# Selective state-space mixer with grouped RMS norm and Sinkhorn-mixed residual streams

A Trainium2 kernel in raw Bass, and a series of changes to it. Each change is traced through the code, then its result is given.

Each call of `mixer_block` handles one half of the tokens and walks eight head groups, each in 20 slots of projection, convolution and gating. A `Plan` gives, for each of the group's eight units, the slots at which its decay rows are loaded, exponentiated, weighed and multiplied, and its entries from slot 20 on run during the next group's step or in `drain`. TensorE writes the projections, transposes and products to PSUM banks; ScalarE computes activations, exponentials and squares; VectorE does the convolution and elementwise work; GpSimd does gating and the reciprocal square root; SP issues most of the loads and stores. Counting semaphores order the engines, with waits computed from the group and unit number. `output_block` then projects the stored result in several passes and combines it with the residual streams.

## The inputs

The reference program's inputs, by name, type and shape:

~~~text
L0_attn_hidden_states: float32 [4, 512, 1024]
L0_attn_in_proj_w: float32 [10304, 1024]
L0_attn_conv_weight: float32 [6144, 4]
L0_attn_conv_bias: float32 [6144]
L0_attn_dt_bias: float32 [64]
L0_attn_A_log: float32 [64]
L0_attn_D: float32 [64]
L0_attn_norm_weight: float32 [4096]
L0_attn_out_proj_w: float32 [1024, 4096]
L0_ffn_W_res: float32 [16, 1024]
L0_ffn_W_pre: float32 [4, 1024]
L0_ffn_W_post: float32 [4, 1024]
L0_ffn_H_res_base: float32 [4, 4]
L0_ffn_H_pre_base: float32 [4]
L0_ffn_H_post_base: float32 [4]
L0_ffn_gate: float32 [1]
L0_ffn_W_branch: float32 [256, 256]
~~~

## The kernel

This version passes the check below. Parts that the changes do not touch are left out, as marked.

~~~python
from contextlib import ExitStack
import concourse.bass as bass
from concourse import mybir
F32 = mybir.dt.float32
F32R = mybir.dt.float32r
ALU = mybir.AluOpType
ACT = mybir.ActivationFunctionType
AX = mybir.AxisListType
P = 128
TOKENS, DM = 2048, 1024
SEQ = 512
HALF = 1024
HALVES = TOKENS // HALF
SEQS = HALF // SEQ
NT = HALF // P
CHUNKS = SEQ // P
KT = DM // P
HEADS, HD, GROUPS = 64, 64, 8
HPG = HEADS // GROUPS
GC = HPG * HD
XT = GC // P
INNER = HEADS * HD
CONV_TILES = XT + 2
TILES = CONV_TILES + XT
SLOTS = TILES * SEQS
CONV_SLOTS = CONV_TILES * SEQS
GATE_SLOTS = XT * SEQS
OT = INNER // P
STREAMS, CW = 4, 256
SMALL = HEADS + STREAMS * STREAMS + 2 * STREAMS
LN_EPS, NORM_EPS, RMS_EPS = 1e-5, 1e-5, 1.1920929e-07
TAU = 0.1
SINKHORN = 50
LOG_ZERO = -110.0
def need(eng, sem, value):
    if isinstance(value, int) and value <= 0:
        return
    eng.wait_ge(sem, value)
WIDTH = [SEQ - k * P for k in range(CHUNKS)]
OFFSET = [sum(WIDTH[:k]) for k in range(CHUNKS)]
SPAN = sum(WIDTH)
UNITS = XT * SEQS
RING = 3
RING_USES = [len(range(b, UNITS, RING)) for b in range(RING)]
ORDER = [XT, XT + 1] + list(range(XT)) + list(range(CONV_TILES, TILES))
class Core:
    def __init__(self, nc, ctx, dram):
        self.nc, self.dram = nc, dram
        self.phase_sems = []
        def sb(name, shape, dt=F32):
            return ctx.enter_context(nc.sbuf_tensor(name, shape, dt))
        self.bank = [ctx.enter_context(nc.psum_tensor(f"bank{i}", [P, 512], F32)) for i in range(8)]
        self.ident = sb("ident", [P, P])
        self.mask = sb("mask", [P, SEQ])
        self.neg_half = sb("neg_half", [P, NT])
        self.mean = sb("mean", [P, 2 * NT])
        self.rstd = sb("rstd", [P, 2 * NT])
        self.res_logits = sb("res_logits", [P, 2 * NT, STREAMS * STREAMS])
        self.h_post = sb("h_post", [P, 2 * NT, STREAMS])
        self.gate_value = sb("gate_value", [P, 1])
    def semaphore(self, name):
        self.phase_sems.append(self.nc.alloc_semaphore(name=name))
        return self.phase_sems[-1]
# ... lines 64 to 68 left out
def prefetch_x(sp, d, mix, half, loaded):
    for t in range(XT):
        sp.dma_start(mix.xbc[:, t, :], d["x"][half * NT + t]).then_inc(loaded, 16)
class Mixer:
    def __init__(self, nc, ctx):
        def sb(name, shape, dt=F32):
            return ctx.enter_context(nc.sbuf_tensor(name, shape, dt))
        self.conv_w = sb("conv_w", [P, GROUPS, CONV_TILES, 5])
        self.norm_w = sb("norm_w", [P, GROUPS, XT])
        self.d_ch = sb("d_ch", [P, OT])
        self.a_neg = sb("a_neg", [P, HEADS])
        self.x_hi = sb("x_hi", [P, KT, HALF], F32R)
        self.x_lo = sb("x_lo", [P, KT, HALF], F32R)
        self.xbc = sb("xbc", [P, CONV_TILES, HALF])
        self.dt = sb("dt", [P, NT, HEADS])
        self.cum = sb("cum", [P, NT, HEADS])
        self.dec = sb("dec", [P, NT, HEADS])
class Plan:
    def __init__(self, cb, load, mult, gate_from):
        self.cb, self.bc = cb, [s + 1 for s in cb]
        self.load, self.mult = load, mult
        self.exp = [s - 3 + h for s in mult for h in range(2)]
        self.turn = [s - 2 for s in mult]
        self.attn = [s - 1 for s in mult]
        self.square = [s + 1 for s in mult]
        self.gate = [max(s + 1, gate_from + 1 + u) for u, s in enumerate(mult)]
        self.norm = [s + 2 for s in mult[-SEQS:]]
        self.var = [s + 3 for s in mult[-SEQS:]]
        self.rc = [s + 4 for s in mult[-SEQS:]]
        self.rb = [s + 5 for s in mult[-SEQS:]]
        self.scale = [s + 6 for s in mult[-SEQS:]]
        self.store = [s + 7 for s in mult[-SEQS:]]
def due(table, s):
    return [i for i, at in enumerate(table) if at == s]
FIRST = Plan(cb=[9, 10], load=[9, 10, 12, 14, 15, 17, 19, 20], mult=[13, 14, 16, 18, 19, 21, 23, 24],
             gate_from=CONV_SLOTS)
LATER = Plan(cb=[4, 6], load=[4, 5, 7, 10, 12, 14, 16, 18], mult=[9, 11, 13, 15, 17, 19, 21, 23],
             gate_from=CONV_SLOTS)
DRAIN = max(LATER.store) + 1
FILL = {2 * NT - 5: (0, 4), 2 * NT: (4, KT)}
EARLY_TURN = 4
def mixer_block(nc, core, mix, half):
    d = core.dram
    bank_proj = core.bank[0:2]
    bank_tr = core.bank[2]
    bank_y = core.bank[5:7]
    cb_out = [core.bank[3][:, 0:WIDTH[0]], core.bank[4][:, 0:WIDTH[1]], core.bank[7][:, 0:WIDTH[2]],
              core.bank[4][:, WIDTH[1]:WIDTH[1] + WIDTH[3]]]
    bank_small = core.bank[2:4]
    bank_cum, bank_tot, bank_branch, bank_mixed = core.bank[3], core.bank[4], core.bank[6], core.bank[2]
    bank_hm = [core.bank[5], core.bank[7], core.bank[3]]
    with ExitStack() as ctx:
        def sb(name, shape, dt=F32):
            return ctx.enter_context(nc.sbuf_tensor(f"{name}_{half}", shape, dt))
        def sem(name):
            return core.semaphore(f"{name}_{half}")
# ... lines 125 to 145 left out
        def flat(t):
            return t[:, :, :].rearrange("p a b -> p (a b)")
        def by_head(ap):
            return ap.rearrange("p (t h) -> p t h", h=HEADS)
# ... lines 150 to 166 left out
        LG = SMALL - HEADS
# ... lines 168 to 185 left out
        branch_done, branch_copied = sem("branch_done"), sem("branch_copied")
        branch_stored = [sem("branch_stored0"), sem("branch_stored1")]
        w_loaded = [sem("w_loaded0"), sem("w_loaded1")]
        w_hi_done, w_split = sem("w_hi_done"), sem("w_split")
        proj_done, conv_taken, gate_taken = sem("proj_done"), sem("conv_taken"), sem("gate_taken")
        tap_done, conv_step, tanh_done, silu_done = sem("tap_done"), sem("conv_step"), sem("tanh_done"), sem("silu_done")
        gate_done = sem("gate_done")
        cum_loaded = [sem(f"cum_loaded{i}") for i in range(RING)]
        fall_done, exp_done, cb_done, bc_done = sem("fall_done"), sem("exp_done"), sem("cb_done"), sem("bc_done")
        x_turned, dtx_done, attn_done, multiplied = sem("x_turned"), sem("dtx_done"), sem("attn_done"), sem("multiplied")
        y_done, squared, added, gated = sem("y_done"), sem("squared"), sem("added"), sem("gated")
        normed, var_done, rstd_done, scaled = sem("normed"), sem("var_done"), sem("nrstd_done"), sem("scaled")
        rstd_stored = [sem(f"rstd_stored{q}") for q in range(SEQS)]
        rstd_loaded = [sem(f"rstd_loaded{q}") for q in range(SEQS)]
        stored = [sem(f"stored{q}") for q in range(SEQS)]
        x_ahead = sem("x_ahead")
        params_loaded, masks, params_done, a_exp = sem("params_loaded"), sem("masks"), sem("params_done"), sem("a_exp")
        first_half = half == 0
        x_here = 16 if first_half else 0
        tap_ready = sem("tap_ready")
        block = ctx.enter_context(nc.Block())
        ADDS = UNITS - SEQS
        def groups(eng, step):
            step(0, FIRST, None, False)
            step(1, LATER, FIRST, False)
            with eng.Fori(2, GROUPS - 1) as g:
                step(g, LATER, LATER, False)
            step(GROUPS - 1, LATER, LATER, True)
        def open_groups(g, s, plan, before):
            return ([(g - 1, before, s + SLOTS)] if before else []) + [(g, plan, s)]
        def drain(piece):
            for s in range(SLOTS, DRAIN):
                piece(GROUPS - 1, LATER, s)
        def toks(q, k):
            return slice(q * SEQ + k * P, q * SEQ + (k + 1) * P)
        @block.sync
        def _(sp):
            w_tiles = d["w_in"].rearrange("g m p k c -> (g m) p k c")
            def load_w(g, m):
                n = TILES * g + m
                need(sp, w_split, n - 1)
                sp.dma_start(w_raw[:, m % 2, :, :], w_tiles[TILES * g + ORDER[m]]).then_inc(w_loaded[m % 2], 16)
            def load_bx(t):
                if t >= 2:
                    sp.wait_ge(mix_step, 3 * (t - 1))
                else:
                    sp.wait_ge(small_copied, 2)
                sp.dma_start(bx[t % 2], d["x"][half * NT + t]).then_inc(bx_loaded[t % 2], 16)
            def load_cum(g, u, first):
                c, q = divmod(u, SEQS)
                if first and u < RING:
                    sp.wait_ge(cum_stored, 16)
                    if u == 1:
                        sp.wait_ge(summed, 2)
                    if u == 2:
                        sp.wait_ge(mix_turned, NT)
                elif u >= RING:
                    sp.wait_ge(multiplied, UNITS * g + u - RING + 1)
                else:
                    sp.wait_ge(multiplied, UNITS * (g - 1) + max(range(u, UNITS, RING)) + 1)
                sp.dma_start(attn[u % RING][:, :, :],
                             d["cum"][half, q, bass.ds(g * HPG + 2 * c, 2), :].partition_broadcast(P)
                             ).then_inc(cum_loaded[u % RING], 16)
            def piece(g, plan, s):
                for u in due(plan.load, s):
                    load_cum(g, u, plan is FIRST)
                for q in due(plan.rc, s):
                    sp.wait_ge(rstd_done, SEQS * g + q + 1)
                    sp.dma_start(d["rc"][q].rearrange("(p k) -> p k", k=CHUNKS), rstd[:, q, :]).then_inc(rstd_stored[q], 16)
                for q in due(plan.rb, s):
                    sp.wait_ge(rstd_stored[q], 16 * (g + 1))
                    sp.dma_start(rstd_b[:, q, :], d["rc"][q].partition_broadcast(P)).then_inc(rstd_loaded[q], 16)
                for q in due(plan.store, s):
                    sp.wait_ge(scaled, SEQS * g + q + 1)
                    sp.dma_start(d["y"][half, bass.ds(g * XT, XT), :, q * SEQ:(q + 1) * SEQ].rearrange("k p i -> p k i"),
                                 gate[:, :, q * SEQ:(q + 1) * SEQ]).then_inc(stored[q], 16)
            def step(g, plan, before, last):
                for s in range(SLOTS):
                    if plan is FIRST and s < NT:
                        load_bx(s)
                    if s % 2 == 0:
                        ahead = s // 2 + 3
                        if ahead < TILES:
                            load_w(g, ahead)
                        elif not last:
                            load_w(g + 1, ahead - TILES)
                    for group in open_groups(g, s, plan, before):
                        piece(*group)
            def load_x(t):
                sp.wait_ge(turned, 2 * (t - XT) + 2)
                sp.dma_start(xt[:, t % XT, :], d["x"][half * NT + t]).then_inc(x_loaded[t % XT], 16)
# ... lines 277 to 280 left out
            if first_half:
                sp.dma_start(mix.conv_w[:, :, :, :], d["conv_w"]).then_inc(params_loaded, 16)
                sp.dma_start(mix.norm_w[:, :, :], d["norm_w"]).then_inc(params_loaded, 16)
                sp.dma_start(d_heads, d["D"].partition_broadcast(P)).then_inc(params_loaded, 16)
                sp.dma_start(mix.a_neg[:, :], d["A_log"].partition_broadcast(P)).then_inc(params_loaded, 16)
                sp.dma_start(core.gate_value[:, :], d["gate"].partition_broadcast(P)).then_inc(params_loaded, 16)
            load_w(0, 0)
            load_w(0, 1)
            for t in range(XT, NT):
                load_x(t)
            sp.dma_start(dt_bias, d["dt_bias"].partition_broadcast(P)).then_inc(rows_loaded, 16)
            sp.dma_start(base, d["base"].partition_broadcast(P)).then_inc(rows_loaded, 16)
            sp.dma_start(w_branch, d["w_branch"]).then_inc(branch_w_loaded, 16)
            load_w(0, 2)
            groups(sp, step)
            drain(piece)
            if half + 1 < HALVES:
                sp.wait_ge(y_done, UNITS * GROUPS)
                prefetch_x(sp, d, mix, half + 1, x_ahead)
                sp.wait_ge(x_ahead, 16 * XT)
            for q in range(SEQS):
                sp.wait_ge(stored[q], 16 * GROUPS)
            for i in range(2):
                sp.wait_ge(branch_stored[i], 16 * NT // 2)
            sp.wait_ge(cum_stored, 16)
            for q in range(SEQS):
                sp.wait_ge(rstd_stored[q], 16 * GROUPS)
        @block.gpsimd
        def _(pool):
            def gate_y(g, u):
                c, q = divmod(u, SEQS)
                part = gate[:, c, q * SEQ:(q + 1) * SEQ]
                pool.wait_ge(y_done, UNITS * g + u + 1)
                pool.wait_ge(gate_done, GATE_SLOTS * g + u + 1)
                pool.tensor_tensor(part, part, y[:, u % 2, :], ALU.mult).then_inc(gated, 1)
            def add_square(g, u):
                q = u % SEQS
                n = ADDS * g + u - SEQS
                pool.wait_ge(squared, UNITS * g + u + 1)
                if u >= 2 * SEQS:
                    pool.wait_ge(added, n - 1)
                pool.tensor_tensor(sums[:, q, :], sums[:, q, :], sq[:, :], ALU.add).then_inc(added, 1)
            def rstd_of(g, q):
                pool.wait_ge(var_done, SEQS * g + q + 1)
                need(pool, rstd_stored[q], 16 * g)
                pool.tensor_tensor(rstd[:, q, :], var_eps[:, q, :], core.neg_half[:, 0:CHUNKS],
                                   ALU.pow).then_inc(rstd_done, 1)
            def scale(g, q):
                part = gate[:, :, q * SEQ:(q + 1) * SEQ]
                pool.wait_ge(rstd_loaded[q], 16 * (g + 1))
                pool.wait_ge(gated, UNITS * g + UNITS - SEQS + q + 1)
                pool.tensor_tensor(part, part, rstd_b[:, q, :].unsqueeze(1).to_broadcast([P, XT, SEQ]),
                                   ALU.mult).then_inc(scaled, 1)
            def piece(g, plan, s):
                for u in due(plan.square, s):
                    if u >= SEQS:
                        add_square(g, u)
                for u in due(plan.gate, s):
                    gate_y(g, u)
                for q in due(plan.var, s):
                    rstd_of(g, q)
                for q in due(plan.scale, s):
                    scale(g, q)
# ... lines 344 to 352 left out
            def front():
                for t in range(NT):
                    col = core.rstd[:, half * NT + t:half * NT + t + 1]
                    pool.wait_ge(aggr_done, t + 1)
                    pool.tensor_scalar(lv[:, t:t + 1], mv[:, t, 1:2], LN_EPS, None, ALU.add).then_inc(lv_done, 1)
                    pool.wait_ge(lv_done, t + 1)
                    pool.tensor_tensor(col, lv[:, t:t + 1], core.neg_half[:, 0:1], ALU.pow).then_inc(ln_rstd_done, 1)
# ... lines 360 to 367 left out
                pool.wait_ge(rms_step, 2)
                pool.tensor_scalar(rms[:, :], rms[:, :], RMS_EPS, None, ALU.add).then_inc(rms_step, 1)
                pool.wait_ge(rms_step, 3)
                pool.tensor_tensor(rms[:, :], rms[:, :], core.neg_half[:, :], ALU.pow).then_inc(rms_step, 1)
            def mix_streams(t):
# ... lines 373 to 382 left out
                pool.tensor_tensor(mixed[t % 2], bx[t % 2][:, 0:CW], bx[t % 2][:, CW:2 * CW], ALU.add).then_inc(mix_step, 1)
            def step(g, plan, before, last):
                if plan is FIRST:
                    for t in range(NT):
                        mix_streams(t)
                for s in range(SLOTS):
                    for group in open_groups(g, s, plan, before):
                        piece(*group)
# ... lines 391 to 396 left out
        def _(act):
            def split_hi(g, m):
                n = TILES * g + m
                act.wait_ge(w_loaded[m % 2], 16 * ((TILES // 2) * g + m // 2 + 1))
                need(act, proj_done, SLOTS * g + 2 * (m - 1))
                act.activation(w_hi[m % 2][:, :, :], w_raw[:, m % 2, :, :], ACT.Copy).then_inc(w_hi_done, 1)
            def split_next_hi(g, s, last):
                if s % 2 == 0:
# ... lines 405 to 409 left out
            def tap(g, s):
# ... lines 411 to 414 left out
                act.activation(acc[:, s % 2, :], bank_proj[s % 2][:, :], ACT.Identity,
                               bias=tap_par[:, m, 1:2], scale=tap_par[:, m, 0:1]).then_inc(tap_done, 1)
            def tap_params(g):
                act.activation(tap_par[:, :, :], mix.conv_w[:, g, :, 3:5], ACT.Copy).then_inc(tap_ready, 1)
            def tanh(g, s):
                act.wait_ge(conv_taken, CONV_SLOTS * g + s + 1)
                act.activation(th[:, s % 2, :], acc[:, s % 2, :], ACT.Tanh).then_inc(tanh_done, 1)
            def gate_in(g, s):
# ... lines 423 to 425 left out
                if v < 2:
                    act.wait_ge(silu_done, CONV_SLOTS * g + s - 1)
                    need(act, stored[q], 16 * g)
                else:
                    act.wait_ge(gate_done, GATE_SLOTS * g + v - 1)
                act.activation(th[:, s % 2, :], bank_proj[s % 2][:, :], ACT.Tanh, scale=0.5).then_inc(tanh_done, 1)
                act.activation(gate[:, t, q * SEQ:(q + 1) * SEQ], bank_proj[s % 2][:, :], ACT.Identity,
                               scale=mix.norm_w[:, g, t:t + 1]).then_inc(gate_taken, 1)
            def exps(g, u, h):
                c, q = divmod(u, SEQS)
                tile = attn[u % RING][:, h, :]
                head = bass.ds(g * HPG + 2 * c + h, 1)
                if h == 0:
                    act.wait_ge(cum_loaded[u % RING], 16 * (RING_USES[u % RING] * g + u // RING + 1))
                for k in range(CHUNKS):
                    part = tile[:, OFFSET[k]:OFFSET[k] + P]
                    op = act.activation(part, part, ACT.Relu, bias=mix.cum[:, CHUNKS * q + k, head], scale=-1.0)
                op.then_inc(fall_done, 1)
                for k in range(CHUNKS - 1):
                    part = tile[:, OFFSET[k] + P:OFFSET[k] + WIDTH[k]]
                    act.activation(part, part, ACT.Exp, bias=mix.dec[:, CHUNKS * q + k, head])
                act.wait_ge(fall_done, 2 * UNITS * g + 2 * u + h + 1)
                near = tile[:, 0:2 * WIDTH[0]].rearrange("p (a b) -> p a b", b=WIDTH[0])[:, :, 0:P]
                act.activation(near, near, ACT.Exp, scale=-1.0)
                step = WIDTH[2]
                near = tile[:, OFFSET[2] - P:OFFSET[2] - P + 2 * step].rearrange("p (a b) -> p a b", b=step)[:, :, P:step]
                op = act.activation(near, near, ACT.Exp, scale=-1.0)
                if h == 1:
                    op.then_inc(exp_done, 1)
            def square(g, u):
                c, q = divmod(u, SEQS)
                act.wait_ge(y_done, UNITS * g + u + 1)
                if c == 0:
                    need(act, normed, SEQS * (g - 1) + q + 1)
                    out = sums[:, q, :]
                else:
                    need(act, added, ADDS * g + u - SEQS)
                    out = sq[:, :]
                act.activation(out, y[:, u % 2, :], ACT.Square, scale=GC ** -0.5).then_inc(squared, 1)
            def piece(g, plan, s):
                for i in due(plan.exp, s):
                    exps(g, i // 2, i % 2)
                for u in due(plan.square, s):
                    square(g, u)
            def high(n):
                t, h = divmod(n, 2)
                act.wait_ge(turned, n + 1)
                act.activation(mix.x_hi[:, 4 * h:4 * h + 4, t * P:(t + 1) * P],
                               core.bank[2 + n % 4][:, :].rearrange("p (k c) -> p k c", c=P), ACT.Copy).then_inc(hi_done, 1)
            def early(s):
                if s == 2:
# ... lines 477 to 480 left out
                    act.wait_ge(soft_step, 1)
                    act.activation(soft, soft, ACT.Exp, scale=-1.0).then_inc(soft_step, 1)
                    act.wait_ge(soft_step, 2)
                    act.activation(soft, soft, ACT.Ln, bias=1.0).then_inc(soft_step, 1)
# ... lines 485 to 506 left out
                if 0 <= t < NT:
                    act.wait_ge(mix_turned, t + 1)
                    need(act, branch_done, t - 1)
                    act.activation(mixed_t[t % 2], bank_mixed[:, 0:CW], ACT.Copy).then_inc(mix_copied, 1)
            def step(g, plan, before, last):
                for s in range(SLOTS):
                    if plan is FIRST:
                        early(s)
                    split_next_hi(g, s, last)
                    if s < CONV_SLOTS:
                        tap(g, s)
                        if s:
                            tanh(g, s - 1)
                    else:
                        if s == CONV_SLOTS:
                            tanh(g, s - 1)
                        gate_in(g, s)
                        if s == CONV_SLOTS and not last:
                            tap_params(g + 1)
                    for group in open_groups(g, s, plan, before):
                        piece(*group)
# ... lines 528 to 547 left out
        def _(dve):
            def split_lo(g, m):
                dve.wait_ge(w_hi_done, TILES * g + m + 1)
                need(dve, proj_done, SLOTS * g + 2 * (m - 1))
                dve.tensor_tensor(w_lo[m % 2][:, :, :], w_raw[:, m % 2, :, :], w_hi[m % 2][:, :, :].bitcast(F32),
                                  ALU.subtract).then_inc(w_split, 1)
# ... lines 554 to 560 left out
            def conv(g, s):
                m = ORDER[s // 2]
                dve.wait_ge(tap_done, CONV_SLOTS * g + s + 1)
                for back in (1, 2, 3):
                    if back > 1:
                        dve.wait_ge(conv_step, 2 * (CONV_SLOTS * g + s) + back - 1)
                    dve.scalar_tensor_tensor(acc[:, s % 2, back:], bank_proj[s % 2][:, 0:SEQ - back],
                                             mix.conv_w[:, g, m, 3 - back:4 - back], acc[:, s % 2, back:],
# ... lines 569 to 600 left out
            def times_dt(g, u):
# ... lines 602 to 605 left out
                dve.tensor_tensor(dtx[:, u % 2, :, :].rearrange("p k (h c) -> p k h c", c=HD),
                                  bank_tr[:, :].rearrange("p (k h c) -> p k h c", h=2, c=HD),
                                  steps.unsqueeze(3).to_broadcast([P, CHUNKS, 2, HD]), ALU.mult).then_inc(dtx_done, 1)
            def finish_y(g, u, first):
                c, q = divmod(u, SEQS)
# ... lines 611 to 619 left out
            def variance(g, q):
                dve.wait_ge(normed, SEQS * g + q + 1)
                need(dve, rstd_done, SEQS * (g - 1) + q + 1)
                dve.tensor_scalar(var_eps[:, q, :], bank_y[q][:, 0:CHUNKS],
                                  NORM_EPS, None, ALU.add).then_inc(var_done, 1)
            def piece_ahead(g, plan, s):
                for u in due(plan.attn, s):
                    weigh(g, u)
            def piece(g, plan, s):
                for q in due(plan.bc, s):
                    masked(g, q, plan is FIRST)
                for u in due(plan.turn, s):
                    times_dt(g, u)
                for u in due(plan.mult, s):
                    finish_y(g, u, plan is FIRST)
                for q in due(plan.var, s):
                    variance(g, q)
# ... lines 637 to 643 left out
            def front():
                for t in range(NT):
# ... lines 646 to 663 left out
                    if t == 4 and first_half:
                        dve.wait_ge(params_loaded, 80)
                        dve.tensor_scalar(mix.conv_w[:, :, :, :], mix.conv_w[:, :, :, :], 0.5, None, ALU.mult).then_inc(params_done, 1)
                        dve.tensor_scalar(mix.norm_w[:, :, :], mix.norm_w[:, :, :], 0.5, None, ALU.mult).then_inc(params_done, 1)
                        dve.wait_ge(a_exp, 1)
                        dve.tensor_scalar(mix.a_neg[:, :], mix.a_neg[:, :], -1.0, None, ALU.mult).then_inc(params_done, 1)
                        by_pair = d_heads.rearrange("p (n two) -> p n two", two=2)
                        for i in range(2):
# ... lines 672 to 678 left out
            def over_tiles(row, n):
                return row.unsqueeze(1).to_broadcast([P, NT // 2, n])
            def early(s):
                if s == 1:
# ... lines 683 to 699 left out
                    dve.tensor_copy(core.res_logits[:, half * NT:(half + 1) * NT, :], logits[:, :, 0:STREAMS * STREAMS])
                    dve.tensor_reduce(sm_max, two, AX.X, ALU.max).then_inc(lg_step, 1)
                    dve.wait_ge(lg_step, 4)
                    dve.tensor_tensor(sm, two, sm_max.unsqueeze(3).to_broadcast([P, NT, 2, STREAMS]),
                                      ALU.subtract).then_inc(lg_step, 2)
                if s == 2:
                    dve.wait_ge(z_done, 2)
                    dve.tensor_scalar(mix.dt[:, :, :], z, 0.0, None, ALU.max).then_inc(dt_step, 1)
                    dve.wait_ge(lg_exp, 1)
                    dve.tensor_reduce(sm_sum, sm, AX.X, ALU.add).then_inc(lg_step, 1)
# ... lines 710 to 716 left out
                if s == 3:
# ... lines 718 to 723 left out
                    dve.wait_ge(dt_step, 3)
                    dve.tensor_scalar(decays, decays, LOG_ZERO, None, ALU.max).then_inc(dt_step, 1)
                if s == 6:
                    tot = bank_tot[:, :].rearrange("p (q k h) -> p q k h", q=SEQS, h=HEADS)
# ... lines 728 to 737 left out
                if 0 <= t < NT:
                    dve.wait_ge(bx_loaded[t % 2], 16 * (t // 2 + 1))
                    dve.tensor_scalar(bx[t % 2], bx[t % 2], mv[:, t, 0:1],
                                      core.rstd[:, half * NT + t:half * NT + t + 1],
                                      ALU.subtract, ALU.mult).then_inc(bx_done, 1)
            def step(g, plan, before, last):
                for s in range(SLOTS):
                    split_next_lo(g, s, last)
                    for group in open_groups(g, s, plan, before):
                        piece_ahead(*group)
                    if plan is FIRST:
                        early(s)
                    if s < CONV_SLOTS:
                        conv(g, s)
                        if s:
                            silu(g, s - 1)
                    else:
                        if s == CONV_SLOTS:
                            silu(g, s - 1)
                        gate_silu(g, s)
                    for group in open_groups(g, s, plan, before):
                        piece(*group)
            def last_piece(g, plan, s):
                piece_ahead(g, plan, s)
                piece(g, plan, s)
# ... lines 763 to 766 left out
        def _(pe):
            def project(g, s, part=(0, KT)):
                m, q = divmod(s, SEQS)
                pe.wait_ge(w_split, TILES * g + m + 1)
                if s < 2:
                    need(pe, gate_taken, GATE_SLOTS * (g - 1) + GATE_SLOTS - 1 + s)
                elif s < CONV_SLOTS + 2:
                    pe.wait_ge(conv_taken, CONV_SLOTS * g + s - 1)
                else:
                    pe.wait_ge(gate_taken, GATE_SLOTS * g + s - CONV_SLOTS - 1)
                out = bank_proj[s % 2][:, :]
                for k in range(*part):
# ... lines 779 to 783 left out
                if part[1] == KT:
                    mm.then_inc(proj_done, 1)
            def scores(g, q):
                pe.wait_ge(silu_done, CONV_SLOTS * g + SEQS + q + 1)
                need(pe, bc_done, SEQS * g + q)
                need(pe, cum_hm_copied, 3 * SEQS)
                for k in range(CHUNKS):
                    mm = pe.matmul(cb_out[k], xbc[:, XT, toks(q, k)], xbc[:, XT + 1, q * SEQ + k * P:(q + 1) * SEQ],
                                   start=True, stop=True)
                mm.then_inc(cb_done, 1)
            def turn_x(g, u, first):
                c, q = divmod(u, SEQS)
                pe.wait_ge(silu_done, CONV_SLOTS * g + 2 * SEQS + u + 1)
                need(pe, dtx_done, UNITS * g + u)
                if first and u == 0:
                    pe.wait_ge(mix_copied, NT)
                for k in range(CHUNKS):
                    mm = pe.transpose(bank_tr[:, k * P:(k + 1) * P], xbc[:, c, toks(q, k)], core.ident[:, :])
                mm.then_inc(x_turned, 1)
            def mult(g, u, first):
                pe.wait_ge(attn_done, UNITS * g + u + 1)
                pe.wait_ge(dtx_done, UNITS * g + u + 1)
                need(pe, y_done, UNITS * g + u - 1)
                if u < SEQS:
                    need(pe, var_done, SEQS * (g - 1) + u + 1)
                if first and u == 1:
                    pe.wait_ge(branch_copied, NT)
                for k in range(CHUNKS):
                    for h in range(2):
                        mm = pe.matmul(bank_y[u % 2][h * HD:(h + 1) * HD, k * P:SEQ], dtx[:, u % 2, k, h * HD:(h + 1) * HD],
                                       attn[u % RING][:, h, OFFSET[k]:OFFSET[k] + WIDTH[k]],
                                       start=(k == 0), stop=(k == CHUNKS - 1))
                mm.then_inc(multiplied, 1)
            def channel_sums(g, q):
                pe.wait_ge(added, ADDS * g + ADDS - SEQS + q + 1)
                by_phase = sums[:, q, :].rearrange("p (i k) -> p k i", k=CHUNKS)
                for k in range(CHUNKS):
                    mm = pe.matmul(bank_y[q][:, k:k + 1], by_phase[:, k, :], one, start=True, stop=True)
                mm.then_inc(normed, 1)
            def piece(g, plan, s):
                for q in due(plan.cb, s):
                    scores(g, q)
                for u in due(plan.turn, s):
                    turn_x(g, u, plan is FIRST)
                for u in due(plan.mult, s):
                    mult(g, u, plan is FIRST)
                for q in due(plan.norm, s):
                    channel_sums(g, q)
            def front():
                pair = 2 * P
                def small_products(n):
# ... lines 835 to 838 left out
                    for k in range(KT):
                        pe.matmul(out, small_hi[:, k, :], mix.x_hi[:, k, toks], start=(k == 0), stop=False)
                        pe.matmul(out, small_hi[:, k, :], mix.x_lo[:, k, toks], start=False, stop=False)
                        mm = pe.matmul(out, small_lo[:, k, :], mix.x_hi[:, k, toks], start=False, stop=(k == KT - 1))
                    mm.then_inc(small_done, 1)
                if first_half:
                    pe.wait_ge(masks, 5)
                for n in range(2 * NT):
# ... lines 847 to 849 left out
                    for k in range(4):
                        mm = pe.transpose(core.bank[2 + n % 4][:, k * P:(k + 1) * P],
                                          xt[:, t % XT, (4 * h + k) * P:(4 * h + k + 1) * P], core.ident[:, :])
                    mm.then_inc(turned, 1)
                    if n % 4 == 1 and n > 4:
                        small_products(n // 4 - 1)
# ... lines 856 to 859 left out
            def small_to_tokens():
                pe.wait_ge(small_copied, 2)
                for i, b in enumerate(bank_small):
                    for t in range(4 * i, 4 * i + 4):
                        mm = pe.transpose(b[:, (t % 4) * SMALL:(t % 4 + 1) * SMALL],
                                          small[:, t * P:(t + 1) * P], core.ident[0:SMALL, 0:SMALL])
                    mm.then_inc(to_tokens, 1)
            def early(s):
                if s == 4:
                    pe.wait_ge(dt_step, 4)
                    pe.matmul(bank_cum[:, :], causal, decays.rearrange("p t h -> p (t h)"),
                              start=True, stop=True).then_inc(summed, 1)
                    pe.matmul(bank_tot[:, :], ones, decays.rearrange("p t h -> p (t h)"),
                              start=True, stop=True).then_inc(summed, 1)
                if s in (6, 7):
                    q = s - 6
# ... lines 876 to 879 left out
                    for i, table in enumerate([near[0], near[1], ahead[0], ahead[2], near[1], near[2], ahead[1],
                                               near[2], near[3], near[3]]):
                        mm = pe.transpose(bank_hm[i // 4][0:HEADS, (i % 4) * P:(i % 4 + 1) * P], table, core.ident[:, :])
                    mm.then_inc(cum_turned, 1)
                t = s - EARLY_TURN
                if 0 <= t < NT:
# ... lines 886 to 889 left out
                    for c in range(2):
                        mm = pe.matmul(bank_branch[:, 0:CW], mixed_t[t % 2][:, c * P:(c + 1) * P],
                                       w_branch[:, c, :], start=(c == 0), stop=(c == 1))
                    mm.then_inc(branch_done, 1)
            def turn_mixed(t):
                pe.wait_ge(mix_step, 3 * (t + 1))
                pe.wait_ge(lg_step, 2)
                need(pe, mix_copied, t)
                for c in range(2):
                    mm = pe.transpose(bank_mixed[:, c * P:(c + 1) * P], mixed[t % 2][:, c * P:(c + 1) * P], core.ident[:, :])
                mm.then_inc(mix_turned, 1)
            def step(g, plan, before, last):
                for s in range(SLOTS):
                    if plan is not FIRST:
                        project(g, s)
                    elif s:
                        project(g, s, (0, KT // 2))
                        if s == 1:
                            small_to_tokens()
                        if 0 <= s - EARLY_TURN < NT:
                            turn_mixed(s - EARLY_TURN)
                        project(g, s, (KT // 2, KT))
                    if plan is FIRST:
                        early(s)
                    for group in open_groups(g, s, plan, before):
                        piece(*group)
# ... lines 916 to 918 left out
def output_block(nc, core):
    d = core.dram
    bank = core.bank
    NS = STREAMS
    PASSES = 2 * HALVES
    ROWS = 2 * NT
    with ExitStack() as ctx:
        def sb(name, shape, dt=F32):
            return ctx.enter_context(nc.sbuf_tensor(name, shape, dt))
        def sem(name):
            return core.semaphore(name)
# ... lines 930 to 963 left out
        TURNS = OT // 2 - 2
        SK_TURNS = (TURNS, (SINKHORN - 1) // 2 - TURNS)
        SK_AHEAD = SINKHORN - 1 - 2 * sum(SK_TURNS)
        def k_steps(eng, p, one, extra=None, begin=None):
            n = SK_TURNS[p]
            if p == 0:
# ... lines 970 to 985 left out
        F_PARTS = ((0, 6), (6, 14), (14, NS * NS), (0, 0))
        def tile_steps(eng, p, one, part):
            def turn(i, last):
                for q in range(4):
# ... lines 990 to 998 left out
        def _(sp):
            def load(p, i, j):
                need(sp, k_split, OT * p + 2 * i + j - 1)
                sp.dma_start(y_raw[:, j, :], d["y"][p // 2, 2 * i + j]).then_inc(k_loaded[j], 16)
                sp.dma_start(w_raw[:, j, :], d["w_out"][p % 2, 2 * i + j]).then_inc(k_loaded[j], 16)
            for p in range(2):
                k_steps(sp, p, load)
            def load_tile(n, i, p, part):
                if part < 2:
                    half = slice(part * 512, (part + 1) * 512)
                    sp.dma_start(xq[:, half], d["x"][n][:, half]).then_inc(tile_loaded, 16)
                else:
                    sp.dma_start(br[:, :], d["branch"][p - 2, :, i, :]).then_inc(tile_loaded, 16)
            def tile(n, i, p, q, last):
                if q and not (last and p == PASSES - 1):
                    sp.wait_ge(tile_xn, n + 1)
                    sp.wait_ge(post_done, NS * n + NS)
                    load_tile(n + 1, 0 if last else i + 1, p + 1 if last else p, q - 1)
            for part in range(3):
                load_tile(0, 0, 2, part)
            for p in range(2, PASSES):
                tile_steps(sp, p, load, tile)
        @block.gpsimd
        def _(pool):
            def tile(n, i, p, q, last):
                if q:
                    return
                pool.dma_start(o_sb[:, :], d["x"][n]).then_inc(o_loaded, 16)
                width = DM if p == 2 else 512
                pool.wait_ge(o_loaded, 16 * n + 16)
                if p == 3:
                    pool.tensor_copy(x_keep[:, i, :], o_sb[:, 512:]).then_inc(x_kept, 1)
                pool.wait_ge(s_mul, n + 1)
                pool.tensor_tensor(o_sb[:, 0:width], tf[:, 0:width], o_sb[:, 0:width], ALU.add).then_inc(o_done, 1)
                pool.wait_ge(o_done, n + 1)
                if p == 3:
                    pool.wait_ge(x_kept, i + 1)
                pool.nop(nofuse=True)
                pool.dma_start(d["out"][n][:, 0:width], o_sb[:, 0:width]).then_inc(o_stored, 16)
                pool.wait_ge(o_stored, 16 * n + 16)
                pool.nop(nofuse=True)
            for p in range(2, PASSES):
                tile_steps(pool, p, lambda p, i, j: None, tile)
            for t in range(0, NT, 2):
                pool.wait_ge(last_mul, t + 1)
                pool.tensor_tensor(f_keep[:, t, :], f_keep[:, t, :], x_keep[:, t, :], ALU.add).then_inc(last_done[0], 1)
            pool.wait_ge(o_stored, 16 * ROWS)
# ... lines 1046 to 1101 left out
            def over_rows(a):
                return a.unsqueeze(3).to_broadcast([P, ROWS, NS, NS])
            def over_columns(a):
                return a.unsqueeze(2).to_broadcast([P, ROWS, NS, NS])
# ... lines 1106 to 1136 left out
            def extra(p, i, j):
                iterate(SK_AHEAD + 2 * (p * SK_TURNS[0]) + 2 * i + j)
# ... lines 1139 to 1208 left out
        def _(pe):
            def products(p, i, j, first=False, last=False):
                pe.wait_ge(k_split, OT * p + 2 * i + j + 1)
                for t in range(NT):
                    if first and p:
                        pe.wait_ge(evacuated[t % 2], NT // 2 * (p - 1) + t // 2 + 1)
                    toks = slice(t * P, (t + 1) * P)
                    pe.matmul(bank[t][:, :], y_hi[j][:, toks], w_hi[j][:, :], start=first, stop=False)
                    pe.matmul(bank[t][:, :], y_hi[j][:, toks], w_lo[j][:, :], start=False, stop=False)
                    mm = pe.matmul(bank[t][:, :], y_lo[j][:, toks], w_hi[j][:, :], start=False, stop=last)
                mm.then_inc(k_done, 1)
            for p in range(PASSES):
                products(p, 0, 0, first=True)
                products(p, 0, 1)
                with pe.Fori(1, OT // 2 - 1) as i:
                    products(p, i, 0)
                    products(p, i, 1)
                products(p, OT // 2 - 1, 0)
                products(p, OT // 2 - 1, 1, last=True)
def program(nc, x, w_in, w_small, conv_w, norm_w, D, dt_bias, A_log, base, w_branch, gate, w_out, out):
    def scratch(name, shape):
        return nc.dram_tensor(name, shape, F32, kind="Internal").ap()
# ... lines 1231 to 1242 left out
def kernel(**inputs):
# ... lines 1244 to 1249 left out
    def tiles(w):
        n = w.shape[0] // (GROUPS * P)
        return w.reshape(GROUPS, n, P, KT, P).transpose(0, 1, 4, 3, 2)
# ... lines 1253 to 1276 left out
    args = {n: nc.dram_tensor(f"in_{n}", v.shape, mybir.dt.from_np(v.dtype), kind="ExternalInput").ap()
            for n, v in arrays.items()}
    args["out"] = nc.dram_tensor("out", (2 * NT, P, DM), F32, kind="ExternalOutput").ap()
# ... lines 1280 to 1283 left out
~~~

## The check

Each version is built for the chip and then run in the instruction-level simulator with its race detector on. The run must end, and the outputs must be finite and agree with the reference within bounds. A version can fail by a data race (a PSUM bank conflict among them), a semaphore race, a deadlock, NaN or inf, wrong values, a read of memory that it has not written, or a refusal by the build. The simulator fills memory that was never written with NaN and refuses most reads of bytes that still belong to an earlier tile.

## Change 1, to the kernel above

~~~diff
--- before.py
+++ after.py
@@ -84,10 +84,10 @@
         self.cum = sb("cum", [P, NT, HEADS])
         self.dec = sb("dec", [P, NT, HEADS])
 class Plan:
-    def __init__(self, cb, load, mult, gate_from):
+    def __init__(self, cb, load, mult, gate_from, exp=None):
         self.cb, self.bc = cb, [s + 1 for s in cb]
         self.load, self.mult = load, mult
-        self.exp = [s - 3 + h for s in mult for h in range(2)]
+        self.exp = exp or [s - 3 + h for s in mult for h in range(2)]
         self.turn = [s - 2 for s in mult]
         self.attn = [s - 1 for s in mult]
         self.square = [s + 1 for s in mult]
@@ -104,7 +104,9 @@
              gate_from=CONV_SLOTS)
 LATER = Plan(cb=[4, 6], load=[4, 5, 7, 10, 12, 14, 16, 18], mult=[9, 11, 13, 15, 17, 19, 21, 23],
              gate_from=CONV_SLOTS)
-DRAIN = max(LATER.store) + 1
+LAST = Plan(cb=[4, 6], load=[4, 5, 7, 10, 12, 14, 15, 17], mult=[9, 11, 13, 14, 16, 18, 20, 21],
+            gate_from=CONV_SLOTS, exp=[6, 7, 8, 9, 10, 11, 11, 12, 13, 14, 15, 16, 17, 18, 18, 19])
+DRAIN = max(LAST.store) + 1
 FILL = {2 * NT - 5: (0, 4), 2 * NT: (4, KT)}
 EARLY_TURN = 4
 def mixer_block(nc, core, mix, half):
@@ -210,12 +212,12 @@
             step(1, LATER, FIRST, False)
             with eng.Fori(2, GROUPS - 1) as g:
                 step(g, LATER, LATER, False)
-            step(GROUPS - 1, LATER, LATER, True)
+            step(GROUPS - 1, LAST, LATER, True)
         def open_groups(g, s, plan, before):
             return ([(g - 1, before, s + SLOTS)] if before else []) + [(g, plan, s)]
         def drain(piece):
             for s in range(SLOTS, DRAIN):
-                piece(GROUPS - 1, LATER, s)
+                piece(GROUPS - 1, LAST, s)
         def toks(q, k):
             return slice(q * SEQ + k * P, q * SEQ + (k + 1) * P)
         @block.sync
@@ -461,7 +463,9 @@
                 else:
                     need(act, added, ADDS * g + u - SEQS)
                     out = sq[:, :]
-                act.activation(out, y[:, u % 2, :], ACT.Square, scale=GC ** -0.5).then_inc(squared, 1)
+                act.activation(out.rearrange("p (k i) -> p i k", k=CHUNKS),
+                               y[:, u % 2, :].rearrange("p (i k) -> p i k", k=CHUNKS),
+                               ACT.Square, scale=GC ** -0.5).then_inc(squared, 1)
             def piece(g, plan, s):
                 for i in due(plan.exp, s):
                     exps(g, i // 2, i % 2)
@@ -816,9 +820,8 @@
                 mm.then_inc(multiplied, 1)
             def channel_sums(g, q):
                 pe.wait_ge(added, ADDS * g + ADDS - SEQS + q + 1)
-                by_phase = sums[:, q, :].rearrange("p (i k) -> p k i", k=CHUNKS)
                 for k in range(CHUNKS):
-                    mm = pe.matmul(bank_y[q][:, k:k + 1], by_phase[:, k, :], one, start=True, stop=True)
+                    mm = pe.matmul(bank_y[q][:, k:k + 1], sums[:, q, k * P:(k + 1) * P], one, start=True, stop=True)
                 mm.then_inc(normed, 1)
             def piece(g, plan, s):
                 for q in due(plan.cb, s):
~~~

The change gives the last group its own plan, `LAST`, with earlier loads, exponentials and products, and makes `square` write its output chunk by chunk so that `channel_sums` reads contiguous slices of `sums`. Two things are to be checked: whether every wait under `LAST` is met by work issued earlier in its engines' orders, and whether `channel_sums` yields the token order in which `rstd` is stored to `rc`.

`LAST` agrees with `LATER` for units 0 to 2, and group 6's tail ends with `LATER.store` = [28, 30], slot 10 of the last step. The first moved entry is unit 3's `exps` at 11. In `load_cum`, units 3 to 7 load at 10, 12, 14, 15 and 17 and wait on `multiplied` for products at 9, 11, 13, 14 and 16. Each unit's second `exps` stands at 7, 9, 11, 12, 14, 16, 18 or 19, after its load and one slot before `weigh`; `mult` comes one slot after `weigh`. `add_square` for units 6 and 7 runs at 21 and 22, ahead of `channel_sums` at 22 and 23. The step issues entries below 20 and `drain` those from 20 to 28, where `LAST.store` = [27, 28] ends. `turn_x` waits for `dtx_done` of the unit before and `mult` for `y_done` of two units before, both from earlier slots; `gate_y` of unit u comes at 13 + u or later, after `gate_silu` at 12 + u. Each of these waits points backwards.

`square` maps column 4i + k of `y` to column 128k + i, in `sums` and `sq` alike. Slice k therefore gives row p of `bank_y[q]` token 4p + k. The store pattern `"(p k) -> p k"` puts it at 4p + k of `rc`, the column that `scale` multiplies.

Verdict: it passes the check.

Result: the version passed the check.

## Change 2, on top of change 1

~~~diff
--- before.py
+++ after.py
@@ -212,7 +212,7 @@
             step(1, LATER, FIRST, False)
             with eng.Fori(2, GROUPS - 1) as g:
                 step(g, LATER, LATER, False)
-            step(GROUPS - 1, LAST, LATER, True)
+            step(GROUPS - 1, LATER, LATER, True)
         def open_groups(g, s, plan, before):
             return ([(g - 1, before, s + SLOTS)] if before else []) + [(g, plan, s)]
         def drain(piece):
~~~

The change runs the last group's `step` under `LATER`, while `drain` goes on using `LAST` and a `DRAIN` taken from `LAST.store`. Two things are to be checked: whether the entries of `LATER` below `SLOTS` and those of `LAST` from `SLOTS` on issue each `exps`, `turn_x`, `square` and `gate_y` exactly once, and whether each semaphore wait in `drain` has its matching increment.

`LATER.exp` puts unit 6 at slots 18 and 19 and unit 7 at 20 and 21, while `LAST.exp` ends at 19. With `SLOTS` = 20, neither the step nor `drain` issues `exps` for unit 7. The same gap takes `turn_x` of unit 7 (21 against 19), `weigh` of unit 6 (20 against 19), and `square` and `gate_y` of unit 5 (20 against 19).

`exp_done` rises once per unit, so it ends at 7 * 8 + 7 = 63. In slot 20 `last_piece` calls `piece_ahead` first, and `LAST.attn` has unit 7 there: `weigh(7, 7)` needs that unit's exponentials, count 64. It blocks the VectorE queue with `finish_y(7, 6)` behind it.

`weigh` has served units 0 to 5, so `attn_done` stays at 62 and `mult(7, 6)` waits for 63. `y_done` stays at 62, and `square(7, 6)` waits for 63. `squared` stops at 61, and `add_square(7, 6)` waits for 63. SP waits for `rstd_done` 15 from the blocked Pool. Later, `mult(7, 7)` would also lack `dtx_done` 64. The kernel deadlocks.

Verdict: it deadlocks.

Result: the version deadlocked.

~~~text
DeadlockException: Deadlock detected!
simulate(): machine quiescent with 5 timeline(s) still parked — deadlock:
  The program has branches, so an instruction said to be still to come may never run.
  Core 0: DVE is stuck at I-4466 (EventSemaphore, just before kernel.py:603): exp_done_0 (Sem157) is 63 and must be >= 64. Everything found on this core that adds to it has run; ACT I-2930 (Activation, kernel.py:454) is the last in program order.
  Core 0: PL is stuck at I-789 (EventSemaphore, just before kernel.py:324): squared_0 (Sem165) is 61 and must be >= 63. ACT I-2933 (Activation, kernel.py:466) would add 1, but comes 1 instruction after I-2932, where ACT is stuck; 1 more instruction would add to it.
[cut]
~~~

## Change 3, on top of change 1

~~~diff
--- before.py
+++ after.py
@@ -217,7 +217,7 @@
             return ([(g - 1, before, s + SLOTS)] if before else []) + [(g, plan, s)]
         def drain(piece):
             for s in range(SLOTS, DRAIN):
-                piece(GROUPS - 1, LAST, s)
+                piece(GROUPS - 1, LATER, s)
         def toks(q, k):
             return slice(q * SEQ + k * P, q * SEQ + (k + 1) * P)
         @block.sync
~~~

The change makes `drain` follow `LATER`, while the last group's `step` still follows `LAST` and `DRAIN` still comes from `LAST.store`. Two things are to be checked: whether `LAST` below `SLOTS` and `LATER` from `SLOTS` on together issue each unit's `exps`, `turn_x` and other pieces exactly once, and whether `range(SLOTS, DRAIN)` reaches every entry of `LATER.store`.

`LAST.turn` ends with unit 7 at slot 19, so the step issues `turn_x` and `times_dt` for all eight units. `LATER.turn` has unit 7 at 21, so `drain` issues them again; unit 7's `exps` also come twice, at 18 and 19 and again at 20 and 21.

`turn_x` guards `bank_tr`, bank 2, by `need(pe, dtx_done, UNITS * g + u)`, which is 63 for unit 7 and covers reads through unit 6. The second call asks for the same 63, already passed. On TensorE no piece lies between the calls: `LAST.mult` has no 19, `LATER.mult` has no 20, and turns precede products at 21. The second four transposes can thus rewrite bank 2 while slot 19's `times_dt(7, 7)` reads its 512 columns. The Trainium skill's PSUM page calls this a collision on the chip, whatever the bytes.

`LATER.store` is [28, 30] and `DRAIN` is 29, so the last store for q = 1 is missing and `stored[1]` ends at 112 of 128. That wait stands after SP's drain, behind slot 19's read, so the data race is met first.

Verdict: it fails with a data race.

Result: the version failed with a data race.

~~~text
PsumBankConflict: PSUM bank conflict (core 0): DVE READ(bank2) and the earlier PE WRITE(bank2) both use PSUM bank 2, partitions 0-31, and nothing orders them: the earlier instruction is PE instruction #4938 and engine DVE is only synchronized with PE instructions through #4934. Two engines may not access one 2048-byte PSUM bank within the same 32-partition quadrant at the same time, reads included and whether or not their bytes overlap (here partitions 0-127 on PE and 0-127 on DVE): the bank is one single-ported RAM per partition and the hardware does not arbitrate. On trn2 the NEFF runs to completion and NRT reports TRAINIUM_NC_ERROR_TYPE_PSUM_COLLISION (NRT_EXEC_COMPLETED_WITH_ERR, code 1004), a colliding read can return corrupted data and a colliding Activation or DVE write is mostly dropped; measured for every pairing of a PE write, an Activation read or write and a DVE read or write in one block, clean across quadrants and across banks. Order the two with a semaphore wait, or put them on different banks. (neuron-cc's scheduler fences such pairs, in a pass concourse does not run; Tile serializes the accesses to each PSUM bank.)
[cut]
~~~

## Change 4, to the kernel above

~~~diff
--- before.py
+++ after.py
@@ -195,8 +195,7 @@
         x_turned, dtx_done, attn_done, multiplied = sem("x_turned"), sem("dtx_done"), sem("attn_done"), sem("multiplied")
         y_done, squared, added, gated = sem("y_done"), sem("squared"), sem("added"), sem("gated")
         normed, var_done, rstd_done, scaled = sem("normed"), sem("var_done"), sem("nrstd_done"), sem("scaled")
-        rstd_stored = [sem(f"rstd_stored{q}") for q in range(SEQS)]
-        rstd_loaded = [sem(f"rstd_loaded{q}") for q in range(SEQS)]
+        rstd_stored, rstd_loaded = sem("rstd_stored"), sem("rstd_loaded")
         stored = [sem(f"stored{q}") for q in range(SEQS)]
         x_ahead = sem("x_ahead")
         params_loaded, masks, params_done, a_exp = sem("params_loaded"), sem("masks"), sem("params_done"), sem("a_exp")
@@ -251,10 +250,10 @@
                     load_cum(g, u, plan is FIRST)
                 for q in due(plan.rc, s):
                     sp.wait_ge(rstd_done, SEQS * g + q + 1)
-                    sp.dma_start(d["rc"][q].rearrange("(p k) -> p k", k=CHUNKS), rstd[:, q, :]).then_inc(rstd_stored[q], 16)
+                    sp.dma_start(d["rc"][q].rearrange("(p k) -> p k", k=CHUNKS), rstd[:, q, :]).then_inc(rstd_stored, 16)
                 for q in due(plan.rb, s):
-                    sp.wait_ge(rstd_stored[q], 16 * (g + 1))
-                    sp.dma_start(rstd_b[:, q, :], d["rc"][q].partition_broadcast(P)).then_inc(rstd_loaded[q], 16)
+                    sp.wait_ge(rstd_stored, 16 * (SEQS * g + q + 1))
+                    sp.dma_start(rstd_b[:, q, :], d["rc"][q].partition_broadcast(P)).then_inc(rstd_loaded, 16)
                 for q in due(plan.store, s):
                     sp.wait_ge(scaled, SEQS * g + q + 1)
                     sp.dma_start(d["y"][half, bass.ds(g * XT, XT), :, q * SEQ:(q + 1) * SEQ].rearrange("k p i -> p k i"),
@@ -303,8 +302,7 @@
             for i in range(2):
                 sp.wait_ge(branch_stored[i], 16 * NT // 2)
             sp.wait_ge(cum_stored, 16)
-            for q in range(SEQS):
-                sp.wait_ge(rstd_stored[q], 16 * GROUPS)
+            sp.wait_ge(rstd_stored, 16 * GROUPS * SEQS)
         @block.gpsimd
         def _(pool):
             def gate_y(g, u):
@@ -322,12 +320,12 @@
                 pool.tensor_tensor(sums[:, q, :], sums[:, q, :], sq[:, :], ALU.add).then_inc(added, 1)
             def rstd_of(g, q):
                 pool.wait_ge(var_done, SEQS * g + q + 1)
-                need(pool, rstd_stored[q], 16 * g)
+                need(pool, rstd_stored, 16 * (SEQS * g + q))
                 pool.tensor_tensor(rstd[:, q, :], var_eps[:, q, :], core.neg_half[:, 0:CHUNKS],
                                    ALU.pow).then_inc(rstd_done, 1)
             def scale(g, q):
                 part = gate[:, :, q * SEQ:(q + 1) * SEQ]
-                pool.wait_ge(rstd_loaded[q], 16 * (g + 1))
+                pool.wait_ge(rstd_loaded, 16 * (SEQS * g + q + 1))
                 pool.wait_ge(gated, UNITS * g + UNITS - SEQS + q + 1)
                 pool.tensor_tensor(part, part, rstd_b[:, q, :].unsqueeze(1).to_broadcast([P, XT, SEQ]),
                                    ALU.mult).then_inc(scaled, 1)
~~~

The change replaces the per-`q` semaphores `rstd_stored` and `rstd_loaded` with one of each, and recounts their waits over both values of `q`. Two things are to be checked: whether each count awaited on `rstd_stored` is reached only once the store it stands for has landed, and whether each count awaited on `rstd_loaded` in `scale` is reached only once that `q`'s part of `rstd_b` has landed.

Number the stores to `rc` n = SEQS * g + q. SP issues store n after `rstd_done` reaches n + 1, and `rstd_of` raises that only after `need(pool, rstd_stored, 16 * (SEQS * g + q))`, which is 16n. Store 1 thus leaves only when store 0 has added all its 16. One store at a time is in flight on `rstd_stored`, and 16(n + 1) does mean that store n has landed.

`FIRST.rb` is [28, 29] and `FIRST.scale` is [29, 30]. In slot 28 SP issues the broadcast into `rstd_b[:, 0, :]`; in slot 29 it waits only for `rstd_stored` 32, which concerns store 1, and issues the broadcast into `rstd_b[:, 1, :]`. Nothing between them waits on `rstd_loaded`, so both can be in flight and together add 32 to it. `scale(0, 0)` waits for 16. The Trainium skill's DMA page says that a transfer's increments come from engines finishing independently, so early increments of the second broadcast can fill the count while part of the first is outstanding. The wait on `gated` orders no broadcast. This is a semaphore race, and on a chip `scale` could read stale columns.

Verdict: it fails with a semaphore race.

Result: the version failed with a semaphore race.

~~~text
SemaphoreRace: Pool (I-608) waits for semaphore $173 rstd_loaded_0 >= 16, which can be met by SP (I-152) (incremented it to 16) and also by SP (I-154) (incremented it to 32): on hardware the wait may pass after either.
~~~

## Change 5, to the kernel above

~~~diff
--- before.py
+++ after.py
@@ -224,7 +224,7 @@
             def load_w(g, m):
                 n = TILES * g + m
                 need(sp, w_split, n - 1)
-                sp.dma_start(w_raw[:, m % 2, :, :], w_tiles[TILES * g + ORDER[m]]).then_inc(w_loaded[m % 2], 16)
+                sp.dma_start(w_raw[:, m % 2, :, :], d["w_in"][g, ORDER[m]]).then_inc(w_loaded[m % 2], 16)
             def load_bx(t):
                 if t >= 2:
                     sp.wait_ge(mix_step, 3 * (t - 1))
~~~

The change makes `load_w` index `d["w_in"]` by group and tile instead of indexing the merged view `w_tiles`. Two things are to be checked: whether `d["w_in"][g, ORDER[m]]` names the same weight tile as before when `g` is the `Fori` variable or that plus one, and whether the resulting access pattern has the shape and order of the `w_raw` slice it fills.

`w_tiles` is `d["w_in"].rearrange("g m p k c -> (g m) p k c")`, which merges group and tile, and its index steps `TILES` = 10 per group. Its row `TILES * g + ORDER[m]` starts (10g + `ORDER[m]`) tile strides in. Indexing g and `ORDER[m]` separately gives g group strides of 10 tiles plus `ORDER[m]` tiles, the same start. `Fori(2, GROUPS - 1)` gives g from 2 to 6. `ahead` runs from 3 to 12, so tiles 0 to 2 are loaded with g + 1, at most 7, and `last` drops them in group 7. The first index stays within 0 to 7. The loop variable already serves as a plain index, alone in `mix.norm_w[:, g, t:t + 1]` and plus one in `mix.conv_w[:, g, :, 3:5]` through `tap_params(g + 1)`.

The merged view lost one axis to its index and left p, k, c. The new form loses g and m and leaves the same p, k, c with the same strides, the order in which `w_raw[:, m % 2, :, :]` was filled. `need(sp, w_split, n - 1)` and the increment of `w_loaded[m % 2]` are untouched, so buffer reuse keeps its order.

Verdict: it passes the check.

Result: the version passed the check.

## Change 6, to the kernel above

~~~diff
--- before.py
+++ after.py
@@ -804,8 +804,6 @@
                 pe.wait_ge(attn_done, UNITS * g + u + 1)
                 pe.wait_ge(dtx_done, UNITS * g + u + 1)
                 need(pe, y_done, UNITS * g + u - 1)
-                if u < SEQS:
-                    need(pe, var_done, SEQS * (g - 1) + u + 1)
                 if first and u == 1:
                     pe.wait_ge(branch_copied, NT)
                 for k in range(CHUNKS):
~~~

The change removes from `mult` the wait on `var_done` that preceded the first `SEQS` units of a group. Two things are to be checked: whether the remaining waits on `attn_done`, `dtx_done` and `y_done` order the previous group's `variance` read of `bank_y[q]` before `mult` overwrites it, and whether `variance` precedes `weigh` of the next group's same `q` under both `FIRST` and `LATER`.

`channel_sums` writes columns 0 to 3 of `bank_y[q]` on TensorE, `variance` reads them on VectorE after `normed`, and the next group's `mult` overwrites the bank. The remaining `pe.wait_ge(dtx_done, UNITS * g + u + 1)` asks for the increment of `times_dt(g, u)`, which runs on VectorE too. The Trainium skill's PSUM page states that this queue is strict FIFO and that an engine-attached increment fires at completion. The read is therefore ordered before the overwrite wherever `variance(g - 1, q)` stands ahead of `times_dt(g, q)` in that queue.

`LATER.var` is [24, 26], slots 4 and 6 of the next step; `FIRST.var` is [26, 27], slots 6 and 7. Every group after 0 runs under `LATER`, whose `turn` puts `times_dt` of units 0 and 1 at 7 and 9, and whose `attn` puts `weigh` at 8 and 10. For q = 0, slots 4 and 6 precede 7; for q = 1, slots 6 and 7 precede 9. `weigh` comes later still. In group 0 the removed `need` had the values -1 and 0, which wait for nothing.

Verdict: it passes the check.

Result: the version passed the check.
